# A change to a kernel

A Trainium2 kernel in raw Bass. Each change is traced through the code before it is run; then its result is given, and at the end why.

## The inputs

From the reference program:

~~~python
kernel_name = 'mk_gnn_resnorm_d4_gnn_r16_836a42'
~~~

The reference program's inputs, by name, type and shape:

~~~text
x: float32 [6250, 128]
src: int32 [100000]
dst: int32 [100000]
edge_attr_10: float32 [100000, 10]
edge_attr_4: float32 [100000, 4]
node_vec1: float32 [6250, 1]
L0_gnn_W_sc0: float32 [32, 32]
L0_gnn_W_sc1: float32 [32, 32]
L0_gnn_W_l10: float32 [32, 32]
L0_gnn_W_l11: float32 [32, 32]
L0_gnn_W_l20: float32 [64, 32]
L0_gnn_W_l21: float32 [64, 32]
L0_gnn_W_fc1: float32 [10, 100]
L0_gnn_W_fc2: float32 [100, 128]
L1_gnn_W_msg: float32 [128, 128]
L1_gnn_b_msg: float32 [128]
L1_gnn_W_att: float32 [256, 1]
L1_gnn_b_att: float32 [1]
L1_gnn_W_ih: float32 [384, 128]
L1_gnn_b_ih: float32 [384]
L1_gnn_W_hh: float32 [384, 128]
L1_gnn_b_hh: float32 [384]
L1_gnn_gamma: float32 [128]
L1_gnn_beta: float32 [128]
L2_gnn_W0: float32 [128, 128]
L2_gnn_b0: float32 [128]
L2_gnn_cw0: float32 [4]
L2_gnn_cb0: float32 [1]
L2_gnn_a0: float32 [1]
L2_gnn_g0: float32 [128]
L2_gnn_be0: float32 [128]
L2_gnn_blank0: float32 [128]
L2_gnn_W1: float32 [128, 128]
L2_gnn_b1: float32 [128]
L2_gnn_cw1: float32 [4]
L2_gnn_cb1: float32 [1]
L2_gnn_a1: float32 [1]
L2_gnn_g1: float32 [128]
L2_gnn_be1: float32 [128]
L2_gnn_blank1: float32 [128]
L3_gnn_enc_W: float32 [128, 128]
L3_gnn_enc_b: float32 [128]
L3_gnn_Wl0: float32 [256, 128]
L3_gnn_bl0: float32 [256]
L3_gnn_Wr0: float32 [256, 128]
L3_gnn_Wl1: float32 [256, 256]
L3_gnn_bl1: float32 [256]
L3_gnn_Wr1: float32 [256, 256]
L3_gnn_Wl2: float32 [256, 256]
L3_gnn_bl2: float32 [256]
L3_gnn_Wr2: float32 [256, 256]
L3_gnn_Wl3: float32 [128, 256]
L3_gnn_bl3: float32 [128]
L3_gnn_Wr3: float32 [128, 256]
L3_gnn_g0: float32 [256]
L3_gnn_b0: float32 [256]
L3_gnn_g1: float32 [256]
L3_gnn_b1: float32 [256]
L3_gnn_g2: float32 [256]
L3_gnn_b2: float32 [256]
L3_gnn_dec_W: float32 [128, 128]
L3_gnn_dec_b: float32 [128]
~~~

## The kernel

This version passes the check below. Parts that the changes do not touch are left out, as marked.

~~~python
import itertools
import math
from contextlib import ExitStack
import concourse.bass as bass
from concourse import mybir
F32 = mybir.dt.float32
I32 = mybir.dt.int32
F16 = mybir.dt.float16
BF16 = mybir.dt.bfloat16
ALU = mybir.AluOpType
ACT = mybir.ActivationFunctionType
DVE_E = mybir.EngineType.DVE
PE_E = mybir.EngineType.PE
ACT_E = mybir.EngineType.Activation
SP_E = mybir.EngineType.SP
P = 128
N_NODES = 6250
N_EDGES = 100000
BLOCKS = -(-N_NODES // P)
NP = BLOCKS * P
GROUP_TILES = 4
RING = 4
GROUPS = 196
EDGE_TILES = -(-N_EDGES // P)
TILES = GROUPS * GROUP_TILES
ITERS = GROUPS // RING
WIN = 128
REGION = 6400
# ... lines 29 to 32 left out
BASIS = 10
SLOTS = 4
EPS = 1e-5
WINDOWS = NP // WIN
# ... lines 37 to 40 left out
def room_for(first, end):
    nodes = expected_node(end) - expected_node(first)
    return 2 * math.ceil((nodes * (1 + 3.5 / math.sqrt(P * (end - first))) + 2) / 2)
def windows_of(first, end, narrow):
    best = {first: (0, [])}
    for to in range(first + 1, end + 1):
        best[to] = min((best[a][0] + room_for(a, to) * (to - a + 2) + 50, best[a][1] + [to])
# ... lines 48 to 64 stand in the diff
COLD_GROUPS = GROUPS - HOT_GROUPS
NEAR_NODES, LATE_FROM, LATE_TO = 2048, 1980, 3164
LATE_COLS = LATE_TO - LATE_FROM
NEAR_ENDS, NEAR_WIDTHS = windows_of(0, HOT_TILES, 30)
# ... lines 69 to 76 stand in the diff
          (HOT_TILES, DENSE_TILES, LATE_FROM, LATE_TO, range(GATE_WINDOWS, DENSE_WINDOWS), LATE_RUNS))
APART = 1 << 15
SUPERS = 2
SUPER_COLS = NEAR_NODES // SUPERS
# ... lines 81 to 83 left out
SLOT_ROWS = 2 * SLOTS + 1
HOT_WIN = 64
STACK = PARTS * PARTS * BASIS
ROUND_COLS = RING * GROUP_TILES * P
EDGE_COLS = (GROUPS + LOOK) * GROUP_TILES * P
SPLIT = 8
SPLIT_COLS = BASIS * EDGE_COLS // P // SPLIT
LEFT = 5
BUILD_TURNS = GROUPS - 6
BUILD_KEYS, KEYS = BLOCKS * max(NEAR_WIDTHS), BLOCKS * max(WIDTHS)
PAIRED = HOT_GROUPS - GROUPS // 2
UNPAIRED = [*range(PAIRED), *range(PAIRED + COLD_GROUPS, HOT_GROUPS)]
assert SPLIT * SPLIT_COLS * P == BASIS * EDGE_COLS and STACK <= P and BUILD_KEYS <= 3 * 512
assert 0 <= PAIRED and PAIRED + COLD_GROUPS <= HOT_GROUPS and BLOCKS < COLD_GROUPS
assert min(b - a for a, b in zip(HOT_CUTS, HOT_CUTS[1:])) > 1
assert MOST_TILES * P <= 2048 and KEYS <= 4 * 512
assert ITERS == BLOCKS and TILES * P >= N_EDGES and REGION >= N_NODES + WIN and CHUNK * CHUNKS == NP
def dense_width(share):
    return ALLOWED[share] + sum(WIDTHS[w] - 1 for w in SHARES[share][4]) + STAGE_COLS
def window_limits():
    rooms, least = [], []
    for share, (_, _, node, end_node, windows, runs) in enumerate(SHARES):
        last = runs[-1][0]
        before = list(itertools.accumulate((WIDTHS[w] - 1 for w in windows), initial=0))
# ... lines 108 to 114 stand in the diff
    total, done, found = sum(costs), 0, [[] for _ in range(groups)]
    for n, cost in enumerate(costs):
        found[int(done * groups / total)].append(n)
        done += cost
# ... lines 119 to 140 left out
class Scope:
# ... lines 142 to 145 left out
        self.first = Scope.BANKS[Scope.turn]
# ... lines 147 to 159 left out
    def sem(self, name):
        self.sems.append(self.nc.alloc_semaphore(f"{self.name}_{name}", self.first + len(self.sems)))
# ... lines 162 to 164 left out
class Gathers:
    def __init__(self, nc, slots):
        self.sems = [nc.alloc_semaphore(f"gathered{k}", 240 + k) for k in range(slots)]
# ... lines 168 to 175 left out
class Loads:
    count = 0
    def __init__(self, nc, name, pairs):
        self.nc, self.name, self.pairs = nc, name, pairs
        self.loaded = nc.alloc_semaphore(f"{name}_loaded", (247, 248, 249, 251, 252, 253, 254, 239, 238, 236, 233, 232)[Loads.count])
# ... lines 181 to 201 left out
def table_phase(nc, name, sources, table, ident, func=None, params=None, rhs=None, row_scale=None, clear=(), loads=None):
    K = len(sources)
    SUB = 7
    W, count = SUB * P, BLOCKS // SUB
    width = K * P if rhs is None else rhs[0].shape[-1]
    with Scope(nc, name) as s:
        stage = s.sb("stage", [P, 2, K, W])
        rows = s.sb("rows", [P, 2, SUB, width])
        turned = s.ps("turned", [P, 2, -(-SUB * width // 512) * 512])
        staged, flipped, evacuated = s.sem("staged"), s.sem("flipped"), s.sem("evacuated")
        stored = [s.sem(f"stored{c}") for c in range(2)]
# ... lines 213 to 218 left out
        def _(act):
            def body(i, c):
# ... lines 221 to 229 left out
                ins.then_inc(staged, 1)
            looped_pairs(act, count, body)
        @block.tensor
        def _(pe):
            def body(i, c):
                if holds_back(i - 1):
                    pe.wait_ge(evacuated, i - 1)
                pe.wait_ge(staged, i + 1)
# ... lines 238 to 249 left out
        def _(dve):
            def body(i, c):
                if holds_back(i - 1):
                    dve.wait_ge(stored[c], (i - c) * 8)
# ... lines 254 to 264 left out
        def _(sp):
            if loads is not None:
                loads.issue(sp)
            def body(i, c):
                sp.wait_ge(evacuated, i + 1)
                sp.dma_start(table[bass.ds(i * W, W), :].rearrange("(b p) f -> p b f", p=P), rows[:, c, :, :])\
                    .then_inc(stored[c], 16)
            looped_pairs(sp, count, body)
            for c in range(2):
                sp.wait_ge(stored[c], 16 * ((count + 1 - c) // 2))
def first_table_phase(nc, X, table, rhs, row_scale, clear, weight_terms, edge_in, left, parts, terms, edges_loaded, split_stored):
    SUB = 7
    W, count = SUB * P, BLOCKS // SUB
    with Scope(nc, "tab0") as s:
        stage, rows = s.sb("stage", [P, 2, W]), s.sb("rows", [P, 2, SUB, P])
        turned = s.ps("turned", [P, 2, 1024])
        staged, flipped, evacuated = s.sem("staged"), s.sem("flipped"), s.sem("evacuated")
        first_made, rest_made, second_made, third_made = (s.sem(n) for n in ("first_made", "rest_made", "second_made", "third_made"))
        stored = [s.sem(f"stored{c}") for c in range(2)]
        block = s.block()
        @block.gpsimd
        def _(pool):
            pieces = [region[:, REGION * i // 4:REGION * (i + 1) // 4] for region in clear for i in range(4)]
            for q in range(SPLIT):
                pool.wait_ge(rest_made, q + 1)
                nc.gpsimd.tensor_copy(parts[q % 2][:, 1, :], left[q % LEFT]).then_inc(second_made, 1)
                nc.gpsimd.memset(pieces[q], 0.0)
        @block.scalar
        def _(act):
            def first_term(q):
                act.wait_ge(edges_loaded, 16 * max(q + 1, LEFT))
                if q >= 2:
                    act.wait_ge(split_stored, 16 * (q - 1))
                nc.scalar.activation(parts[q % 2][:, 0, :], left[q % LEFT], ACT.Copy).then_inc(first_made, 1)
            for i in range(max(count, SPLIT)):
                if i < count:
                    if i >= 2:
                        act.wait_ge(flipped, i - 1)
                    nc.scalar.activation(stage[:, i % 2, :], X[:, i * W:(i + 1) * W], ACT.Identity).then_inc(staged, 1)
# ... lines 304 to 306 left out
        def _(pe):
            for i in range(count):
# ... lines 309 to 311 left out
                pe.wait_ge(staged, i + 1)
# ... lines 313 to 317 left out
        def _(dve):
            def evacuate(i):
                c = i % 2
                if i >= 2:
                    dve.wait_ge(stored[c], 16 * (i // 2))
# ... lines 323 to 342 left out
        def _(sp):
# ... lines 344 to 346 left out
            for i in range(max(count, SPLIT)):
                if i < count:
                    sp.wait_ge(evacuated, i + 1)
                    sp.dma_start(table[i * W:(i + 1) * W, :].rearrange("(b p) f -> p b f", p=P), rows[:, i % 2, :, :])\
                        .then_inc(stored[i % 2], 16)
# ... lines 352 to 357 left out
                if i + LEFT < SPLIT:
                    sp.wait_ge(edges_loaded, 16 * (i + LEFT))
                    sp.dma_start(left[i % LEFT], edge_in[:, (i + LEFT) * SPLIT_COLS:(i + LEFT + 1) * SPLIT_COLS])\
                        .then_inc(edges_loaded, 16)
            for c in range(2):
                sp.wait_ge(stored[c], 16 * ((count + 1 - c) // 2))
# ... lines 364 to 371 left out
def split_table_phase(nc, name, sources, table, params, rhs, room, clear=()):
    K, TURNS = len(sources), 4
    width = rhs[0].shape[-1]
    SUB = 4
# ... lines 376 to 378 left out
    with Scope(nc, name) as s:
        stage = s.sb("stage", [P, 3, K, SUB * P])
# ... lines 381 to 383 left out
        staged, multiplied, evacuated = s.sem("staged"), s.sem("multiplied"), s.sem("evacuated")
        first_made, second_made, third_made = s.sem("first_made"), s.sem("second_made"), s.sem("third_made")
        stored = [s.sem(f"stored{c}") for c in range(3)]
# ... lines 387 to 402 left out
        def _(act):
            def make_stage(i):
# ... lines 405 to 411 left out
                ins.then_inc(staged, 1)
            make_stage(0)
            make_stage(1)
            for i in range(count):
                if i + 2 < count:
                    make_stage(i + 2)
                if i >= 3:
                    act.wait_ge(stored[i % 3], 16 * (i // 3))
# ... lines 420 to 422 left out
        def _(pe):
            for i in range(count):
                if i >= TURNS:
                    pe.wait_ge(evacuated, i - TURNS + 1)
                pe.wait_ge(staged, i + 1)
# ... lines 428 to 449 left out
        def _(sp):
            for i in range(count):
                n, at = len(chunks[i]), chunks[i][0] * P
                sp.wait_ge(third_made, i + 1)
                sp.dma_start(table[at:at + n * P, :].rearrange("(b p) f -> p b f", p=P),
                             parts[:, i % 3, 0:n, :, :].rearrange("p b t f -> p b (t f)")).then_inc(stored[i % 3], 16)
            for c in range(3):
                sp.wait_ge(stored[c], 16 * len(range(c, count, 3)))
def norm_product_phase(nc, name, X, table, ident, eps, rhs, bias, plus=None, parts=None, rest=None, clear=(),
                       loads=None, room_free=()):
    SUB = 7
    W, count, width = SUB * P, BLOCKS // SUB, rhs.shape[-1]
    with Scope(nc, name) as s:
# ... lines 463 to 466 left out
        stage = s.sb("stage", [P, 2, W]) if plus is not None else None
        turned, back, product = s.ps("turned", [P, 2, 1024]), s.ps("back", [P, 1024]), s.ps("product", [P, 1024])
        staged, flipped, counted, aggregated = (s.sem(n) for n in ("staged", "flipped", "counted", "aggregated"))
# ... lines 470 to 472 left out
        stored = [s.sem(f"stored{c}") for c in range(2)]
        block = s.block()
        @block.gpsimd
        def _(pool):
            def add(i):
                if i >= 2:
                    pool.wait_ge(flipped, i - 1)
                nc.gpsimd.tensor_tensor(stage[:, i % 2, :], X[:, i * W:(i + 1) * W], plus[:, i * W:(i + 1) * W],
                                        ALU.add).then_inc(staged, 1)
            def first_term(i):
                c = i % 2
                if i >= 2:
                    pool.wait_ge(stored[c], 16 * (i // 2))
# ... lines 486 to 531 left out
        def _(pe):
            def turn(i):
# ... lines 534 to 536 left out
                if plus is not None:
                    pe.wait_ge(staged, i + 1)
# ... lines 539 to 569 left out
        def _(dve):
# ... lines 571 to 589 left out
            def evacuate(i):
# ... lines 591 to 597 left out
                if i >= 2 and parts is None:
                    dve.wait_ge(stored[c], 16 * (i // 2))
# ... lines 600 to 629 left out
        def _(sp):
            if loads is not None:
                loads.issue(sp)
            for i in range(count):
                c = i % 2
                into = table[i * W:(i + 1) * W, :].rearrange("(b p) f -> p b f", p=P)
                if parts is None:
                    sp.wait_ge(evacuated, i + 1)
                    sp.dma_start(into, found[:, c, :, :]).then_inc(stored[c], 16)
                else:
                    sp.wait_ge(third_made, i + 1)
                    sp.dma_start(into, parts[:, c, :, :, :].rearrange("p b t f -> p b (t f)")).then_inc(stored[c], 16)
            for c in range(2):
                sp.wait_ge(stored[c], 16 * ((count + 1 - c) // 2))
def norm_table_phase(nc, name, X, table, ident, eps, plus=None, normed_by=None, keep=True, clear=(), loads=None):
    SUB = 7
    W = SUB * P
    count = BLOCKS // SUB
    with Scope(nc, name) as s:
        stage = s.sb("stage", [P, 2, W])
# ... lines 650 to 653 left out
        staged, flipped, counted, aggregated = s.sem("staged"), s.sem("flipped"), s.sem("counted"), s.sem("aggregated")
# ... lines 655 to 657 left out
        stored = [s.sem(f"stored{b}") for b in range(2)]
# ... lines 659 to 662 left out
        def _(pool):
            def add(i, c):
# ... lines 665 to 673 left out
                ins.then_inc(staged, 1)
# ... lines 675 to 678 left out
        def _(act):
            def scaled_addend(i, c):
                if holds_back(i - 1):
                    act.wait_ge(staged, i - 1)
# ... lines 683 to 685 left out
            def normalise(i, c):
                act.wait_ge(aggregated, i + 1)
                nc.scalar.activation(sd[:, c, :], mv[:, c, :, 1], ACT.Sqrt, bias=eps[:, 0:1]).then_inc(rooted, 1)
                if holds_back(i - 1):
                    if keep:
                        act.wait_ge(flipped_back, i - 1)
                    act.wait_ge(stored[c], (i - c) * 8)
# ... lines 693 to 708 left out
        def _(pe):
            def turn(i, c):
                if holds_back(i - 1):
                    pe.wait_ge(normed, i - 1)
                pe.wait_ge(staged, i + 1)
# ... lines 714 to 760 left out
        def _(sp):
            if loads is not None:
                loads.issue(sp)
            def body(i, c):
                sp.wait_ge(normed, i + 1)
                sp.dma_start(table[bass.ds(i * W, W), :].rearrange("(b p) f -> p b f", p=P), rows[:, c, :, :])\
                    .then_inc(stored[c], 16)
            looped_pairs(sp, count, body)
            for c in range(2):
                sp.wait_ge(stored[c], 16 * ((count + 1 - c) // 2))
def batchnorm_params_phase(nc, name, items, stats, eps):
    with Scope(nc, name) as s:
        K = len(items)
# ... lines 774 to 837 left out
        self.before = tiles(extra["dst_before"])
# ... lines 839 to 851 left out
def tensor_pass(nc, gathers, name, table, width, idx, rel, iota, bases, aggs, extra):
    A = 2
    with Scope(nc, name) as s:
# ... lines 855 to 871 left out
        build = LateBuild(nc, s, *extra["build"])
        block = s.block()
        @block.sync
        def _(sp):
            sp.wait_ge(extra["split_stored"], 16 * SPLIT)
            stages = list(range(*build.part))
            for i in range(ITERS + 1):
# ... lines 879 to 882 left out
                wide = min(ROUND_COLS, EDGE_COLS - i * ROUND_COLS)
                for j in range(PARTS):
                    sp.dma_start(edge_terms[j * PARTS * BASIS:(j + 1) * PARTS * BASIS, i % 2, 0:wide],
                                 extra["edge_terms"][:, i * ROUND_COLS:i * ROUND_COLS + wide]).then_inc(terms_loaded, 16)
                for q in list(stages):
                    if build.stage_turn(q, BUILD_TURNS) < RING * (i - 1):
                        build.store(sp, stages.pop(0))
            for q in stages:
                build.store(sp, q)
# ... lines 892 to 898 stand in the diff
                h = q % RING
                if holds_back(q - RING + 1):
                    pool.wait_ge(summed, q - RING + 1)
                for t in range(GROUP_TILES):
                    at = q * GROUP_TILES + t
                    nc.gpsimd.indirect_dma_start(
                        rows[:, h, t, :], None, table, bass.IndirectOffsetOnAxis(ap=idx[:, at:at + 1], axis=0)
                    ).then_inc(gathered[h], 16)
        def load_bases(engine, at, count):
            _, values = nc.values_load_multi_w_load_instructions(
                bases[0:1, bass.ds(at, count)], engines=[engine], min_val=0, max_val=N_NODES - 1,
# ... lines 910 to 1023 left out
def gate_pass(nc, gathers, name, table, idx, rel, iota_half, bases, dense, agg, extra):
# ... lines 1025 to 1029 left out
    apart = {single[k * len(single) // len(UNPAIRED)]: g for k, g in enumerate(UNPAIRED)}
# ... lines 1031 to 1033 left out
    with Scope(nc, name) as s:
# ... lines 1035 to 1046 left out
        at_ps = s.ps("at", [P, 512])
        dense_ps, gate_ps = s.ps("dense", [P, 1024]), s.ps("gate", [P, 1024])
# ... lines 1049 to 1071 left out
        def _(sp):
            for n in range(STEPS):
# ... lines 1074 to 1076 left out
                sp.dma_start(counts[:, k, :], dense[b, :, u * SUPER_COLS:(u + 1) * SUPER_COLS]).then_inc(streamed[k], 16)
# ... lines 1078 to 1302 left out
    return next(width for width, end in zip(WIDTHS, HOT_CUTS[1:]) if tile < end)
def sage_pass(nc, gathers, name, table, width, hot_tiles, supers, idx, rel, iota_half, bases, room, aggs, own, inv_count):
    A, G = width // P, GROUP_TILES
# ... lines 1306 to 1318 left out
    with Scope(nc, name) as s:
# ... lines 1320 to 1337 left out
        dense_ps = s.ps("dense", [P, -(-sage_cols // 512) * 512])
# ... lines 1339 to 1390 left out
        def _(pe):
# ... lines 1392 to 1396 left out
            def own_term(i):
# ... lines 1398 to 1400 left out
                K = len(own["sources"])
# ... lines 1402 to 1406 left out
            def dense_step(n):
                k, b, u = n % stream, n % BLOCKS, n // BLOCKS
                if b == 0 and u > 0:
                    pe.wait_ge(dense_kept, u * A)
# ... lines 1411 to 1443 left out
        def _(dve):
# ... lines 1445 to 1460 left out
            def add_up(j, start):
                r = j % 2
                dve.wait_ge(summed, j + 1)
                if j > 0:
                    dve.wait_ge(added, j * A)
# ... lines 1466 to 1489 left out
            def keep_dense(u):
                _, _, nodes, node = supers[u]
                if u > 0:
                    dve.wait_ge(dense_added, u * A)
# ... lines 1494 to 1498 left out
            def add_dense(u):
                _, _, nodes, node = supers[u]
                for a in range(A):
                    dve.wait_ge(dense_kept, u * A + a + 1)
# ... lines 1503 to 1507 left out
            nc.vector.tensor_copy(rel_half, rel[:, hot_groups * G:TILES]).then_inc(halved, 1)
# ... lines 1509 to 1525 left out
            for a in range(A):
                after_last_add(a)
    gathers.end_phase(slot_tiles)
class Far:
    def __init__(self, nc, sb):
        self.any, self.group = sb("far_any", [1, 1], I32), sb("far_group", [1, WINDOWS], I32)
        self.shift = sb("far_shift", [P, WINDOWS])
        self.gathered = nc.alloc_semaphore("far_gathered", 250)
# ... lines 1534 to 1540 stand in the diff
        base_f, delta = s.sb("base_f", [P, BASE_COLS]), s.sb("delta", [P, BASE_COLS])
        ones = s.sb("ones", [P, P])
        passed, stepped = s.sb("passed", [P, BASE_COLS, WINDOWS]), s.sb("stepped", [P, BASE_COLS, WINDOWS])
        last, none, off = s.sb("last", [P, WINDOWS]), s.sb("none", [P, WINDOWS]), s.sb("off", [P, WINDOWS])
        most, top = s.sb("most", [P, 1]), s.sb("top", [1, 1])
        free = [room[:, at:at + DENSE_TILES] for room in rooms for at in range(0, REGION - DENSE_TILES + 1, DENSE_TILES)]
# ... lines 1547 to 1555 left out
        def _(sp):
# ... lines 1557 to 1560 left out
            sp.dma_start(base_bc[:], inputs["bases"][0:1, 1:1 + GROUPS].broadcast_to([P, GROUPS])).then_inc(loaded, 16)
# ... lines 1562 to 1564 left out
            sp.dma_start(hot_room, inputs["hot_room"].broadcast_to([P, DENSE_TILES])).then_inc(loaded, 16)
            sp.dma_start(hot_least, inputs["hot_least"].broadcast_to([P, DENSE_TILES])).then_inc(loaded, 16)
            sp.dma_start(hot_base, inputs["hot_base"].broadcast_to([P, DENSE_TILES])).then_inc(loaded, 16)
            sp.dma_start(hot_width, inputs["hot_width"].broadcast_to([P, DENSE_TILES])).then_inc(loaded, 16)
# ... lines 1569 to 1572 left out
            for load in last_loads:
# ... lines 1574 to 1576 left out
        def _(dve):
            done = 0
            def after(ins):
                nonlocal done
# ... lines 1581 to 1586 stand in the diff
            nc.vector.tensor_tensor(delta[:], base_cols[:, 0, :], base_cols[:, 1, :], ALU.subtract)
            shape = [P, GROUPS, GROUP_TILES]
            after(nc.vector.tensor_tensor(rel[:, 0:TILES].rearrange("p (g t) -> p g t", t=GROUP_TILES),
                                          dst[:].rearrange("p (g t) -> p g t", t=GROUP_TILES),
                                          base_bc[:].unsqueeze(2).broadcast_to(shape), ALU.subtract))
# ... lines 1592 to 1671 left out
def far_pass(nc, far, name, kind, table, width, hot_groups, src_dram, rel, iota, bases, aggs, extra):
    tensor, gate, plain = kind == "tensor", kind == "gate", kind == "sum"
    A = 1 if gate else 2 if tensor else width // P
    T = GROUP_TILES
    before = far.gathers
    with Scope(nc, name) as s:
# ... lines 1678 to 1701 left out
        if plain:
            scaled_sums, scaled = s.sb("scaled_sums", [P, A, WIN]), s.sem("scaled")
        block = s.block()
        def windows(eng, body, group=True, start=False):
# ... lines 1706 to 1734 left out
        def _(act):
            if tensor:
                def body(w, g, _, missed):
# ... lines 1738 to 1740 left out
                    act.wait_ge(far.gathered, w * (16 * T) + before)
# ... lines 1742 to 1746 left out
            if gate:
                def body(w, g, _, missed):
                    act.wait_ge(at_made, w)
                    act.wait_ge(far.gathered, w * (16 * T) + before)
# ... lines 1751 to 1755 left out
        def _(pe):
            def body(w, g, start, missed):
# ... lines 1758 to 1770 left out
                if plain:
                    pe.wait_ge(hot_made, w)
                    pe.wait_ge(far.gathered, w * (16 * T) + before)
# ... lines 1774 to 1794 left out
        def _(dve):
# ... lines 1796 to 1800 left out
            def body(w, g, start, missed):
# ... lines 1802 to 1811 left out
                nc.vector.tensor_tensor(match[:], iota[:].unsqueeze(1).broadcast_to(shape),
                                        moved[:].unsqueeze(2).broadcast_to(shape), ALU.is_equal).then_inc(step, 1)
# ... lines 1814 to 1828 left out
                if tensor:
# ... lines 1830 to 1832 left out
                    dve.wait_ge(far.gathered, w * (16 * T) + before)
# ... lines 1834 to 1898 left out
def slot_tables_phase(nc, slot_sums, slot_idx, inv_count, ident):
    C = SLOT_ROWS
# ... lines 1901 to 2005 left out
def blank_row_phase(nc, name, blank, w_T, b_row, table):
    with Scope(nc, name) as s:
        ps, row = s.ps("ps", [1, P]), s.sb("row", [1, P])
        summed, added, stored = s.sem("summed"), s.sem("added"), s.sem("stored")
        block = s.block()
        @block.tensor
        def _(pe):
            nc.tensor.matmul(ps[:], blank, w_T, start=True, stop=True).then_inc(summed, 1)
# ... lines 2014 to 2018 left out
        def _(sp):
            sp.wait_ge(added, 1)
            sp.dma_start(table[N_NODES:N_NODES + 1, :], row[:]).then_inc(stored, 16)
            sp.wait_ge(stored, 16)
class LateBuild:
    RINGS = 3
    def __init__(self, nc, s, share, part, key, low, offsets, same, iota, dense, stages, stored, room=None):
        self.key_from, _, _, _, self.windows, self.runs = SHARES[share]
        self.part, self.first, self.end = part, self.runs[part[0]][0], self.runs[part[1] - 1][1]
        self.stored, self.offsets, self.same = stored, offsets, same
        self.nc, self.key, self.low, self.iota, self.dense, self.stages = nc, key, low, iota, dense, stages
        self.start, self.tiles = HOT_CUTS[self.first], HOT_CUTS[self.end] - HOT_CUTS[self.first]
        self.most = dense_width(share) - STAGE_COLS
        self.apart = ALLOWED[share] > 0
        keys = BLOCKS * max(WIDTHS[self.first:self.end])
        self.hot_low, self.hot_key = room if room is not None else \
            (s.sb("hot_low", [P, 2, GROUP_TILES, P], BF16), s.sb("hot_key", [P, self.RINGS, keys], BF16))
        self.counts = s.ps("counts", [P, -(-keys // 512) * 512])
# ... lines 2037 to 2043 stand in the diff
        _, values = self.nc.values_load_multi_w_load_instructions(
            self.offsets[0:1, at:at + 1], engines=[engine], min_val=0, max_val=most,
            skip_runtime_bounds_check_because="a window begins within the one before it")
        return values[0]
    def turns(self, turn, count):
        return [t for t in range(self.tiles) if t * count // self.tiles == turn]
    def ended(self, t):
        return [w - self.first for w in range(self.first, self.end) if HOT_CUTS[w + 1] - 1 == self.start + t]
    def one_hots(self, dve, t):
        late, G = self.start - self.key_from + t, GROUP_TILES
        r, c = t % self.RINGS, (t // G) % 2
        if t % G == 0:
# ... lines 2056 to 2058 left out
            self.nc.vector.tensor_tensor(self.hot_low[:, c, 0:n, :], self.iota[:, 0:P].unsqueeze(1).broadcast_to([P, n, P]),
                                         self.low[:, late:late + n].unsqueeze(2).broadcast_to([P, n, P]),
# ... lines 2061 to 2064 left out
        self.nc.vector.tensor_scalar(self.hot_key[:, r, 0:keys], self.iota[:, 0:keys], self.key[:, late:late + 1], None,
                                     ALU.is_equal).then_inc(self.key_made, 1)
    def products(self, pe, t):
        r, G = t % self.RINGS, GROUP_TILES
        w = next(w for w in range(self.first, self.end) if HOT_CUTS[w + 1] > self.start + t)
        begins, ends = self.start + t == HOT_CUTS[w], self.start + t == HOT_CUTS[w + 1] - 1
        if begins and w > self.first:
            pe.wait_ge(self.evicted, w - self.first)
        pe.wait_ge(self.low_made, t // G + 1)
# ... lines 2074 to 2081 stand in the diff
        for at in range(0, keys, 512):
            wide = min(512, keys - at)
            ins = self.nc.tensor.matmul(self.counts[:, at:at + wide], self.hot_low[:, (t // G) % 2, t % G, :],
                                        self.hot_key[:, r, at:at + wide], start=begins, stop=ends)
# ... lines 2086 to 2093 stand in the diff
        first, end, wide = *self.runs[q], WIDTHS[w]
# ... lines 2095 to 2109 stand in the diff
    def store_all(self, sp):
        for q in range(*self.part):
            self.store(sp, q)
    def store(self, sp, q):
        (first, end), n = self.runs[q], len(self.stages)
        sp.wait_ge(self.evicted, end - self.first)
# ... lines 2116 to 2123 stand in the diff
    with Scope(nc, name) as s:
        rows = s.sb("rows", [P, SUB, SLOTS, P])
        t1, t2, t3 = s.sb("t1", [P, SLOTS, P]), s.sb("t2", [P, 2, SLOTS, P]), s.sb("t3", [P, 2, P])
        acc = s.sb("acc", [P, 2, P])
# ... lines 2128 to 2137 left out
        build = LateBuild(nc, s, *late)
# ... lines 2139 to 2248 left out
def sage_phase(nc, name, means, wl, outs, stats):
    M, K = len(outs), len(means)
# ... lines 2251 to 2298 left out
def gnn_kernel(nc, inp, out):
# ... lines 2300 to 2302 left out
    with sbuf:
# ... lines 2304 to 2307 left out
        X, A, B, C, D, E = (sb(n, [P, REGION]) for n in ("x", "ra", "rb", "rc", "rd", "re"))
# ... lines 2309 to 2311 left out
        offsets = sb("offsets", [1, DENSE_TILES], I32)
        iota, ident = sb("iota", [P, WIN]), sb("ident", [P, P])
# ... lines 2314 to 2319 left out
        late_key, late_low = sb("late_key", [P, DENSE_TILES - HOT_TILES]), sb("late_low", [P, DENSE_TILES - HOT_TILES], F16)
# ... lines 2321 to 2331 left out
        hot_rel_at = (3 + SLOTS) * TILES
# ... lines 2333 to 2336 left out
        with ExitStack() as st:
# ... lines 2338 to 2345 left out
            edge_attr = D[:, 0:TILES * 4]
            first = Loads(nc, "first", [(wl1[:], inp["t_l1"]), (wsc[:], inp["t_sc"]), (wa[:], inp["t_l2a"]),
                                        (wb[:], inp["t_l2b"]), (fc1[:], inp["t_fc1"]), (fc2[:], inp["t_fc2"]),
                                        (attr_col[:], inp["attr_col"]), (iota[:], inp["iota"]),
# ... lines 2350 to 2356 stand in the diff
            keys_at = -(-BUILD_KEYS // 2)
            build_iota = C[:, 0:keys_at].bitcast(F16)
            hot_key_at = keys_at + -(-LateBuild.RINGS * BUILD_KEYS // 2)
            build_hot_key = C[:, keys_at:hot_key_at].bitcast(BF16)[:, 0:LateBuild.RINGS * BUILD_KEYS]\
# ... lines 2361 to 2370 stand in the diff
            parts = [E[:, 3 * SPLIT_COLS + k * part_words:3 * SPLIT_COLS + (k + 1) * part_words].bitcast(BF16)
                     .rearrange("p (t c) -> p t c", t=PARTS) for k in range(2)]
            terms, fc1_out = dram("edge_terms", (PARTS, BASIS * EDGE_COLS), BF16), dram("fc1_parts", (PARTS, BASIS, HID), BF16)
            flat_edges = inp["edge_in"].rearrange("k c -> (k c)").rearrange("(p c) -> p c", p=P)
# ... lines 2375 to 2379 left out
                                            for j in range(PARTS) for i in range(PARTS)])
            edges_loaded, split_stored = nc.alloc_semaphore("edges_loaded", 231), nc.alloc_semaphore("split_stored", 230)
            with ExitStack() as tables:
                key = tables.enter_context(nc.sbuf_tensor("key", [P, DENSE_TILES], F32))
# ... lines 2384 to 2390 stand in the diff
                    def _(dve):
                        nc.vector.tensor_copy(late_key[:], key[:, HOT_TILES:DENSE_TILES])
                        nc.vector.tensor_copy(late_low[:], low[:, HOT_TILES:DENSE_TILES])
                        nc.vector.tensor_copy(build_key, key[:, 0:HOT_TILES])
                        nc.vector.tensor_copy(build_low, low[:, 0:HOT_TILES])
                        nc.vector.tensor_copy(build_same, ident[:])
# ... lines 2397 to 2414 left out
            first_table_phase(nc, X, t0, wl1[:], attr_col, [A[:], B[:]], [terms_out, terms_in], flat_edges, left, parts, flat_terms,
                              edges_loaded, split_stored)
            terms_in.await_all()
            attributes.await_all()
            tensor_extra = dict(edge_in=inp["edge_in"], edge_attr=edge_attr, w_fc1=fc1[:], w_fc2=fc2[:], w_terms=fc1_stack[:],
# ... lines 2420 to 2426 stand in the diff
            node_attributes.await_all()
            with ExitStack() as st:
                def w(name, shape, dt=F32):
# ... lines 2430 to 2432 left out
                src, dst, before, high = (D[:, a * TILES:b * TILES].bitcast(I32)
                                          for a, b in ((0, 1), (1, 2), (2, 2 + SLOTS), (2 + SLOTS, 3 + SLOTS)))
                gsum, iota_half = w("gsum", [P, 2]), w("iota_half", [P, WIN], F16)
                msg = st.enter_context(ExitStack())
                wmsg, bmsg = (msg.enter_context(nc.sbuf_tensor(n, [P, P + 1], F32)) for n in ("wmsg", "bmsg"))
                gate_loads = Loads(nc, "gate", [(wmsg[:], inp["g_msg"]), (bmsg[:], inp["g_bmsg"].broadcast_to([P, P + 1])),
# ... lines 2439 to 2462 left out
        for k, (src, dst) in enumerate([(X, B), (B, B)]):
            with ExitStack() as st:
                def w(name, shape, dt=F32):
                    return st.enter_context(nc.sbuf_tensor(f"{name}{k}", shape, dt))
                keys_iota, same = w("keys_iota", [P, KEYS], F16), w("same", [P, P], BF16)
                wT, brow, vec, sc = w("swT", [P, P]), w("sb", [1, P]), w("svec", [P, 3]), w("ssc", [P, 6])
                loads = Loads(nc, f"sort{k}_weights", [(wT[:], inp[f"s_w{k}"]), (brow[:], inp[f"s_b{k}"]), (vec[:], inp[f"s_vec{k}"]),
                                               (sc[:], inp[f"s_sc{k}"].broadcast_to([P, 6])),
                                               (keys_iota[:], inp["wide_iota"])])
                t2 = dram(f"table_sort{k}", (NP, P))
                if k == 0:
                    norm_table_phase(nc, "tab20", X, t2, ident, eps, plus=B, normed_by=(scale[:, 0:1], shift[:, 0:1]),
# ... lines 2475 to 2478 left out
                with Scope(nc, f"same{k}") as s:
                    block = s.block()
                    @block.vector
                    def _(dve):
                        nc.vector.tensor_copy(same[:], ident[:])
# ... lines 2484 to 2490 stand in the diff
                add_normed_phase(nc, f"res2{k}", dst, src, A, scale[:, 0:1], shift[:, 0:1])
        with ExitStack() as st:
            def w(name, shape, dt=F32):
                return st.enter_context(nc.sbuf_tensor("sage_" + name, shape, dt))
            H = 2 * P
            iota_half = w("iota_half", [P, WIN], F16)
# ... lines 2497 to 2535 left out
                far_edges(f"pass3{k}_far", "sum", tab, width, hot_tiles // GROUP_TILES, aggs, inv_count=C)
# ... lines 2537 to 2552 left out
    at = 3 + layer * 6 + 2 * what
    return vec[:, at:at + 2]
def host_layout(inputs):
# ... lines 2556 to 2574 left out
    before = []
# ... lines 2576 to 2587 left out
    rooms, least = window_limits()
# ... lines 2589 to 2639 left out
    o["iota"] = np.tile(np.arange(WIN, dtype=f32), (P, 1))
# ... lines 2641 to 2656 left out
~~~

## The check

Each version is built for the chip and then run in the instruction-level simulator with its race detector on. The run must end, and the outputs must be finite and agree with the reference within bounds. A version can fail by a data race, a semaphore race, a deadlock, NaN or inf, wrong values, a read of memory that it has not written, or a refusal by the build. The simulator fills memory that was never written with NaN and refuses most reads of bytes that still belong to an earlier tile.

## Change 1, to the kernel above

~~~diff
--- before.py
+++ after.py
@@ -48,17 +48,18 @@
                        for a in range(max(first, to - MOST_TILES), to) if a in best and room_for(a, to) <= narrow)
     ends = best[end][1]
     return ends, [room_for(a, b) for a, b in zip([first] + ends, ends)]
-def runs_of(windows, last_node):
+def runs_of(windows, last_node, stages):
     runs, end = [], windows[-1] + 1
     while end > windows[0]:
-        first = end - 1
-        while first > windows[0] and sum(WIDTHS[first - 1:end]) - (end - first + 1) < STAGE_COLS - 1 and \
+        first, fit = end - 1, stages[len(runs) % len(stages)]
+        while first > windows[0] and sum(WIDTHS[first - 1:end]) - (end - first + 1) < fit - 1 and \
                 (runs or expected_node(HOT_CUTS[first - 1]) >= last_node - STAGE_COLS + SURELY):
             first -= 1
         runs, end = [(first, end)] + runs, first
     return runs
 MOST_TILES = 16
 STAGE_COLS = 256
+NEAR_STAGES, LATE_STAGES = (STAGE_COLS, 114), (STAGE_COLS, STAGE_COLS)
 SURELY = 45
 HOT_TILES, DENSE_TILES = 444, 552
 HOT_GROUPS = HOT_TILES // GROUP_TILES
@@ -69,8 +70,8 @@
 LATE_ENDS, LATE_WIDTHS = windows_of(HOT_TILES, DENSE_TILES, 34)
 HOT_CUTS, WIDTHS = [0] + NEAR_ENDS + LATE_ENDS, NEAR_WIDTHS + LATE_WIDTHS
 GATE_WINDOWS, DENSE_WINDOWS = len(NEAR_WIDTHS), len(WIDTHS)
-NEAR_RUNS = runs_of(range(GATE_WINDOWS), NEAR_NODES)
-LATE_RUNS = runs_of(range(GATE_WINDOWS, DENSE_WINDOWS), LATE_TO)
+NEAR_RUNS = runs_of(range(GATE_WINDOWS), NEAR_NODES, NEAR_STAGES)
+LATE_RUNS = runs_of(range(GATE_WINDOWS, DENSE_WINDOWS), LATE_TO, LATE_STAGES)
 LATE_PARTS = ((0, len(LATE_RUNS) // 2), (len(LATE_RUNS) // 2, len(LATE_RUNS)))
 ALLOWED = (0, 96)
 SHARES = ((0, HOT_TILES, 0, NEAR_NODES, range(GATE_WINDOWS), NEAR_RUNS),
@@ -108,7 +109,7 @@
         reaching = [end_node - STAGE_COLS - max(before[last - windows[0]] - at, 0) for at in before[:-1]]
         assert reaching[0] <= node
         rooms += [share * APART + ALLOWED[share] + at for at in before[:-1]]
-        assert ALLOWED[share] + before[runs[0][1] - windows[0]] < STAGE_COLS
+        assert ALLOWED[share] + before[runs[0][1] - windows[0]] < STAGE_COLS or share == 0
         least += [max(node, at) for at in reaching]
     return rooms, least
 def spread_over(costs, groups):
@@ -892,7 +893,8 @@
             sp.wait_ge(build.counted, build.tiles)
             extra["attributes"].issue(sp)
             sp.wait_ge(terms_loaded, 16 * PARTS * (ITERS + 1))
-            sp.wait_ge(build.stored[0], 16 * len(build.runs))
+            for c in range(2):
+                sp.wait_ge(build.stored[c], 16 * len(range(c, len(build.runs), 2)))
         @block.gpsimd
         def _(pool):
             for q in range(GROUPS):
@@ -1534,7 +1536,7 @@
         self.missed = sb("far_missed", [P, DENSE_TILES], BF16)
         self.gathers = 0
 def prep_phase(nc, rel, bases, offsets, key, low, hot_rel, src_idx, wide_iota, far, inputs, ident, loads, pieces, pieces_loaded,
-               last_loads, rooms):
+               last_loads, rooms, blanks):
     with Scope(nc, "prep") as s:
         dst, base_bc = s.sb("dst", [P, TILES], I32), s.sb("base_bc", [P, GROUPS], I32)
         base_cols, starts = s.sb("base_cols", [P, 2, BASE_COLS], I32), s.sb("starts", [P, WINDOWS])
@@ -1581,6 +1583,8 @@
                 done += 1
                 ins.then_inc(step, 1)
                 dve.wait_ge(step, done)
+            for blank in blanks:
+                nc.vector.memset(blank, 0.0)
             dve.wait_ge(loaded, 192)
             nc.vector.memset(ones[:], 1.0)
             nc.vector.tensor_copy(base_f[:], base_cols[:, 0, :])
@@ -2037,7 +2041,9 @@
         self.low_made, self.key_made, self.counted, self.evicted = (s.sem(n) for n in ("low_made", "key_made", "counted", "evicted"))
         self.emptied = s.sem("emptied")
     def empties(self, q):
-        return q < len(self.stages) or q == len(self.runs) - 1
+        return self.apart and q == 0 or q == len(self.runs) - 1
+    def columns(self, q):
+        return self.stages[(len(self.runs) - 1 - q) % len(self.stages)][1]
     def run_of(self, w):
         return next(q for q, (first, end) in enumerate(self.runs) if first <= w < end)
     def position(self, engine, at, most):
@@ -2074,8 +2080,8 @@
         pe.wait_ge(self.key_made, t + 1)
         keys = BLOCKS * WIDTHS[w]
         if ends and w > self.windows[0]:
-            stage = self.staged(self.run_of(w - 1) % len(self.stages))
-            offset = self.position(PE_E, HOT_CUTS[w], STAGE_COLS - 1)
+            stage = self.staged(self.run_of(w - 1))
+            offset = self.position(PE_E, HOT_CUTS[w], self.columns(self.run_of(w - 1)) - 1)
             self.nc.tensor.matmul(self.counts[:, 0:BLOCKS], self.same,
                                   stage[:, :, bass.ds(offset, 1)].rearrange("p b d -> p (b d)"),
                                   start=False, stop=False, skip_group_check=True)
@@ -2086,8 +2092,11 @@
         ins.then_inc(self.counted, 1)
     def stage_turn(self, q, count):
         return (HOT_CUTS[self.runs[q][1]] - self.start - 1) * count // self.tiles
-    def staged(self, c):
-        return self.stages[c][:, 0:NP].bitcast(F16).rearrange("p (b d) -> p b d", d=STAGE_COLS)
+    def stage_words(self, q):
+        region, wide = self.stages[(len(self.runs) - 1 - q) % len(self.stages)]
+        return region[:, 0:BLOCKS * wide // 2]
+    def staged(self, q):
+        return self.stage_words(q).bitcast(F16).rearrange("p (b d) -> p b d", d=self.columns(q))
     def evict(self, act, w):
         w, n = w + self.first, len(self.stages)
         q = self.run_of(w)
@@ -2095,15 +2104,17 @@
         if w == first and q >= n:
             act.wait_ge(self.stored[q % n], 16 * (q // n))
         act.wait_ge(self.counted, HOT_CUTS[w + 1] - self.start)
-        stage = self.staged(q % n)
+        stage = self.staged(q)
         if w == first and self.empties(q):
-            self.nc.scalar.activation(stage, self.iota[:, 0:STAGE_COLS].unsqueeze(1).broadcast_to([P, BLOCKS, STAGE_COLS]),
+            half = self.columns(q) // 2
+            self.nc.scalar.activation(self.stage_words(q).rearrange("p (b d) -> p b d", d=half),
+                                      self.iota[:, 0:half].unsqueeze(1).broadcast_to([P, BLOCKS, half]),
                                       ACT.Copy, scale=0.0).then_inc(self.emptied, 1)
             act.wait_ge(self.emptied, sum(map(self.empties, range(self.part[0], q + 1))))
         if w > self.first:
             act.wait_ge(self.evicted, w - self.first)
         placed = w > first or self.apart and w == self.windows[0]
-        at = self.position(ACT_E, HOT_CUTS[w], STAGE_COLS - wide) if placed else 0
+        at = self.position(ACT_E, HOT_CUTS[w], self.columns(q) - wide) if placed else 0
         self.nc.scalar.activation(stage[:, :, bass.ds(at, wide)],
                                   self.counts[:, 0:BLOCKS * wide].rearrange("p (d b) -> p b d", b=BLOCKS),
                                   ACT.Copy).then_inc(self.evicted, 1)
@@ -2116,8 +2127,8 @@
         if q > 0:
             sp.wait_ge(self.stored[(q - 1) % n], 16 * ((q - 1) // n + 1))
         at = self.position(SP_E, HOT_CUTS[first] + 1, self.most) if q > 0 else 0
-        sp.dma_start(self.dense[:, :, bass.ds(at, STAGE_COLS)].rearrange("b p d -> p b d"),
-                     self.staged(q % n)).then_inc(self.stored[q % n], 16)
+        sp.dma_start(self.dense[:, :, bass.ds(at, self.columns(q))].rearrange("b p d -> p b d"),
+                     self.staged(q)).then_inc(self.stored[q % n], 16)
 def sort_phase(nc, gathers, name, X, H, table, slot_idx, w, ident, stats, spread, late):
     SUB, TURNED = 7, 3
     slot_uses = [len(range(b, BLOCKS, SUB)) for b in range(SUB)]
@@ -2350,7 +2361,7 @@
                                         (X[:, 0:NP], inp["x_T"])])
             attributes = Loads(nc, "attributes", [(edge_attr, inp["edge_attr"])])
             node_attributes = Loads(nc, "node_attributes", [(C[:, 0:NP], inp["attr_row"].broadcast_to([P, NP]))])
-            dense_stored = nc.alloc_semaphore("dense_stored", 237)
+            dense_stored = [nc.alloc_semaphore(f"dense_stored{c}", at) for c, at in enumerate((237, 229))]
             late_stored = [nc.alloc_semaphore(f"late_stored{c}", 234 + c) for c in range(2)]
             t0 = dram("table_tensor", (NP, P))
             dense = [dram(f"dense{k}", (BLOCKS, P, dense_width(k)), F16) for k in range(2)]
@@ -2361,10 +2372,14 @@
                 .rearrange("p (r k) -> p r k", r=LateBuild.RINGS)
             hot_low_at = hot_key_at + GROUP_TILES * P
             build_hot_low = C[:, hot_key_at:hot_low_at].bitcast(BF16).rearrange("p (c t f) -> p c t f", c=2, t=GROUP_TILES)
-            build_key = C[:, hot_low_at:hot_low_at + HOT_TILES]
-            build_low = C[:, hot_low_at + HOT_TILES:hot_low_at + HOT_TILES + HOT_TILES // 2].bitcast(F16)
-            left_at = hot_low_at + HOT_TILES + HOT_TILES // 2
-            build_same = C[:, left_at + (LEFT - 3) * SPLIT_COLS:left_at + (LEFT - 3) * SPLIT_COLS + P // 2].bitcast(BF16)
+            build_stage = C[:, hot_low_at:REGION]
+            assert BLOCKS * NEAR_STAGES[1] // 2 <= REGION - hot_low_at
+            build_at = TILES * 4 + 2 * GROUP_TILES * P
+            build_key = D[:, build_at:build_at + HOT_TILES]
+            build_low = D[:, build_at + HOT_TILES:build_at + HOT_TILES + HOT_TILES // 2].bitcast(F16)
+            build_same = D[:, build_at + 2 * HOT_TILES:build_at + 2 * HOT_TILES + P // 2].bitcast(BF16)
+            left_at = hot_low_at
+            assert left_at + (LEFT - 3) * SPLIT_COLS <= REGION and build_at + 2 * HOT_TILES + P // 2 <= hot_rel_at
             left = [E[:, k * SPLIT_COLS:(k + 1) * SPLIT_COLS] for k in range(3)]\
                 + [C[:, left_at + k * SPLIT_COLS:left_at + (k + 1) * SPLIT_COLS] for k in range(LEFT - 3)]
             part_words = PARTS * SPLIT_COLS // 2
@@ -2384,7 +2399,7 @@
                 low = tables.enter_context(nc.sbuf_tensor("low", [P, DENSE_TILES], F32))
                 prep_phase(nc, rel, bases, offsets, key[:], low[:], hot_rel, src_idx, build_iota, far, inp, ident,
                            [first], [(left[k], flat_edges[:, k * SPLIT_COLS:(k + 1) * SPLIT_COLS]) for k in range(LEFT)],
-                           edges_loaded, [attributes], [A, B])
+                           edges_loaded, [attributes], [A, B], [E[:, 3 * SPLIT_COLS + 2 * part_words:], C[:, left_at + (LEFT - 3) * SPLIT_COLS:]])
                 with Scope(nc, "keys") as s:
                     block = s.block()
                     @block.vector
@@ -2420,7 +2435,7 @@
                                 edge_terms=terms.rearrange("t (k c) -> (t k) c", k=BASIS), split_stored=split_stored,
                                 attributes=node_attributes, room=D[:, TILES * 4:TILES * 4 + 2 * GROUP_TILES * P],
                                 build=(0, (0, len(NEAR_RUNS)), build_key, build_low, offsets, build_same, build_iota,
-                                       dense[0], [E], [dense_stored], (build_hot_low, build_hot_key)))
+                                       dense[0], [(E, NEAR_STAGES[0]), (build_stage, NEAR_STAGES[1])], dense_stored, (build_hot_low, build_hot_key)))
             tensor_pass(nc, gathers, "pass0", t0, P, src_idx, rel, iota, bases, [A, B], tensor_extra)
             far_edges("pass0_far", "tensor", t0, P, 0, [A, B], **tensor_extra)
             early.close()
@@ -2484,7 +2499,7 @@
                 blank_row_phase(nc, f"blank{k}", vec[:, 2:3], wT[:], brow[:], t2)
                 sort_phase(nc, gathers, f"sort{k}", src, A, t2, slot_idx, dict(cw=sc[:, 0:4], cb=sc[:, 4:5], a=sc[:, 5:6]), ident,
                            stats, (inv_cols, ones, C) if k == 0 else None,
-                           (1, LATE_PARTS[k], late_key, late_low, offsets, same[:], keys_iota, dense[1], [D, E],
+                           (1, LATE_PARTS[k], late_key, late_low, offsets, same[:], keys_iota, dense[1], list(zip((D, E), LATE_STAGES)),
                             late_stored))
                 batchnorm_params_phase(nc, f"bn2{k}", [(vec[:, 0:1], vec[:, 1:2], scale[:, 0:1], shift[:, 0:1])],
                                        [stats[:]], eps)
~~~

### Trace

1. The diff, hunk by hunk.
- `runs_of` takes `stages`; the column limit alternates from the last run backwards.
- `NEAR_STAGES` = (256, 114), `LATE_STAGES` = (256, 256); the runs are recut.
- One assert in `window_limits` is waived for share 0.
- `tensor_pass`: the final wait covers `stored[0]` and `stored[1]`.
- `prep_phase`: DVE memsets `blanks` before `dve.wait_ge(loaded, 192)`.
- `empties` is now `apart and q == 0 or q == last`; `columns` is new.
- `products`, `staged`, `stage_words`, `evict`, `store`: the stage buffer is chosen by `(len(runs) - 1 - q) % n`; the blanking writes fp32 words.
- `dense_stored` becomes semaphores 237 and 229.
- `build_stage` = `C[:, hot_low_at:REGION]`; `build_key`, `build_low`, `build_same` move to D; `left[3]`, `left[4]` start at `hot_low_at`.
- Blanks: tail of E, tail of C. Stage lists carry widths.

2. Sizes. BLOCKS = 49, TILES = 784. EDGE_COLS = (196 + LOOK)·512, so SPLIT_COLS = 10·EDGE_COLS/128/8 = 5·(196 + LOOK), about 985 to 1000. `STACK = PARTS·PARTS·10 <= 128` and three terms give PARTS = 3; part_words is about 1500. In E: `left[0..2]` end near 3000, `parts` near 6000, the blank covers the rest to 6400. A 256-wide stage needs 49·128 = 6272 words. The narrow stage needs 49·57 = 2793. With widest near window 30: BUILD_KEYS = 1470, keys_at = 735, hot_key_at = 735 + 2205 = 2940, hot_low_at = 3452. Room 6400 − 3452 = 2948 ≥ 2793. With width 116 it would be 2842, also fitting, so the true widths are not pinned by this; a narrower maximum only gives more room. `left_at + 2·SPLIT_COLS` ≈ 5452 ≤ 6400. Both asserts hold.

3. D layout. build_at = 3136 + 1024 = 4160; key 4160..4604, low 4604..4826, same 5048..5112; `hot_rel_at` = 7·784 = 5488. `edge_attr` is 0..3136 and `room` 3136..4160. All disjoint. The "keys" scope writes all three on DVE before `tensor_pass` reads them. Whether phases in between use D beyond 4160 is in lines left out (2397 to 2414). The gate's `src, dst, before, high` in D are written after pass0.

4. Stage parity against semaphores. The buffer is `(len−1−q) % 2`, the semaphore `q % 2`; runs q and q−2 share both. `evict` waits `stored[q % n] >= 16·(q // n)` for q ≥ 2: q = 2 waits `stored[0]` ≥ 16, the store of run 0; q = 5 waits `stored[1]` ≥ 32, run 3. `store` waits `stored[(q−1) % n] >= 16·((q−1)//n + 1)`, so one store is in flight at a time and overlapping DRAM writes are ordered. The final waits count `range(c, len, 2)` stores each. In `runs_of`, `len(runs)` equals `len−1−q` for the run being cut, so `fit` equals `columns(q)`.

5. Can a stage be overwritten while PE reads it? `products` reads the stage of run q−1 at the last tile of the first window of run q, before `counted` rises. Run q+1 rewrites that buffer only after `act.wait_ge(self.counted, HOT_CUTS[w + 1] - start)` for a later window. Matmuls complete in program order by the Trainium skill's TensorE page, so the read is finished. PE's read follows the eviction by `pe.wait_ge(self.evicted, w - self.first)`.

6. Late parts. With an even number of late runs, parity flips between D and E, consistently in both sort phases. Part 1's first window reads the stage of the run before, left by sort 0; the mapping uses `len(self.runs)` of the whole share, the same in both. Late run 1 is no longer blanked; neither is near run 0.

7. What an unblanked stage carries. `store` sends all `columns(q)` columns, while evictions fill only the placed windows. The remainder is old bytes of E, C or D viewed as F16. Are they written? E: `left[0..2]` by loads, `parts` by the first table phase (terms 0 and 1 printed, term 2 left out), tail by the new memset. C from `hot_low_at`: `left[3]`, `left[4]` by loads, then the blank to REGION. Every word has a writer, so no unwritten read. D and E in the sort phases were used earlier; D words 5112..6272 depend on omitted users such as `hot_rel` and `high`; `high` ends at 5488 and covers 4704..5488, and `hot_rel` starts at 5488. Its length is left out; 444 or 552 words would end at 5932 or 6040, short of 6272. Whether the gate phase fills D or E further is not printed.

8. Old fp32 words seen as F16 include NaN patterns: a low half-word with five exponent bits set occurs in about 1 of 32 words. They reach `dense` by DMA. Do they stay? Each later store begins at the next run's position and overwrites forward. Before the change every store was 256 wide and later runs carried stale counts, likewise overwritten. Now a 256-wide store of run q−1 leaves garbage up to start + 256; run q, if narrow, covers 114 columns from its start; run q+1 begins within run q's stage (offset ≤ 113) and is 256 wide; the last run is 256 wide and blanked. Starts rise and each start lies inside the stage before, so each column at or past the last start and below it + 256 is clean, and columns before are real counts or gaps. Gaps: "a window begins within the one before it", so evicted windows are contiguous. `least` keeps the last start ≥ `end_node − 256`, so readers of columns below NEAR_NODES see only clean data.

9. The carried column. PE reads column `offset` of the previous stage, inside the previous window by the same overlap rule, hence evicted data. Bounds: offset ≤ sum of (width − 1) ≤ 113 in a narrow run by `fit - 1`; placement `at + wide ≤ columns` follows from `sum − count < fit − 1`. In run 0, `at` is 0 for share 0; the waived assert concerns share 0, where the `fit` test is stricter. The offset tables come from omitted prep lines that use the runs.

10. Blank neighbours. The C blank begins at `left_at + 2·SPLIT_COLS`, where `left[4]` ends; the E blank begins after `parts[1]`. The concurrent loads of `left` and `build_iota` are disjoint. `node_attributes` loads `C[:, 0:NP]` after `sp.wait_ge(build.counted, build.tiles)`. That range now includes `build_stage`. Could a narrow store still be reading? SP issued the last store after waiting for run last−1's store, the final narrow run, and all stores precede the load in SP's stream. ACT's narrow evictions precede `evicted`. PE's reads precede `counted`. The last store reads E only. Closed.

11. `left` against `build_stage`: reads of `left` lie in the earlier phase. Blanking activation: fp32 output [128, 49, 128], F16 iota input with scale 0.0, legal on ScalarE; `emptied` waits sum the booleans: near 1 at the last run. Semaphore 229 collides with no printed number; `Scope.BANKS` is left out.

12. Weighing. No printed line shows a fault. Open risks: unwritten words of D in an unblanked late stage (step 7), NaN-pattern bytes passing through `store`, semaphore 229. The riskiest new access is the `node_attributes` load over `build_stage`, closed by `sp.wait_ge(self.stored[(q - 1) % n], ...)` before the last store. The forecast is a pass.

Verdict before the run: it passes the check (chance of passing: 66 in 100).

### Result

The version produced NaN or inf.

~~~text
NonfiniteError: re has 1225 nonfinite elements, 0.0762939453125%
~~~

## Trying a fix

The message names `re`, which is E, and a count of 1225 against 0.0762939453125%, so the checked view has 1,605,632 = 128·49·256 elements. That is a whole 256-wide F16 stage, as `store` hands it to its DMA. Evictions fill only their windows' columns. The rest is old content, and low halves of fp32 words from `left` or later users can have F16 exponent 31. Step 8 saw these patterns but excused them because later stores overwrite them in `dense`; the read comes first. The changed `empties` set this off: it blanks near stages only at the last run and leaves out late run 1. The message does not say which share failed. Each buffer needs finite contents before its first store. Zeroing it in `evict` at its first use covers E, the narrow C stage and the late pair; the `blanks` memsets only reach tails.

~~~diff
--- before.py
+++ after.py
@@ -2042,5 +2042,5 @@
         self.emptied = s.sem("emptied")
     def empties(self, q):
-        return self.apart and q == 0 or q == len(self.runs) - 1
+        return q < len(self.stages) or q == len(self.runs) - 1
     def columns(self, q):
         return self.stages[(len(self.runs) - 1 - q) % len(self.stages)][1]
~~~

Two consecutive runs use both buffers whatever the parity, so runs 0 and 1 zero each stage before its first store; later leftovers are finite counts. The `emptied` wait sums the same predicate and stays consistent. The blanking writes bytes that the run's evictions mostly write anyway, after the same `counted` wait, while PE reads only the other buffer. Remaining risks are a fault hidden behind this one, in the narrow offsets or in semaphore 229, and left-out ACT ordering. Chance of passing: 84 in 100.

The patched version passed the check.

The run confirms that first-use zeroing of both buffers in each share removes the nonfinite read; the patched version was not run on a chip. It does not show which share failed, which earlier writer left the patterns, nor that late run 1 needed the zeroing. The patch cures the fault for the check. It gives up the dropped first-use blanking but keeps the two near stages. By the code it leaves the `blanks` memsets redundant for the stages.

## Why change 1 failed

The deciding rule is inferred from the message: a nonfinite element in a float view that a `dma_start` reads stops the run, whether or not a later reader uses it. The lines were protected before by `q < len(self.stages)` in `empties`: each stage was zeroed at its first use, so later leftovers were finite counts. A chip would likely be unharmed (not run): later ordered stores overwrite those columns of `dense`, as they must for stale counts.

On a chip. Only the checker objects to this; by the code and the pages no harm to the result on a chip follows (not run).

The trace in hindsight. Step 8 reached the fault and released it with "Do they stay?", testing only whether readers of `dense` see the patterns. It assumed without checking that nonfinite values count only where they are consumed, although the check lists "NaN or inf" apart from the demand that the outputs be finite. The store's own read of `self.staged(q)` was already such an access, and no change of schedule avoids it.

Step 7's "Every word has a writer" closed the unwritten read and nothing more: for part of those words the writer wrote fp32, and the reader takes F16. Step 6 noted that near run 0 is no longer blanked, but not that near run 1, the first use of the other buffer, gets no zeroing either.

Step 12 listed "NaN-pattern bytes passing through `store`" as an open risk and ranked the `node_attributes` load above it. That load stands unchanged in the patched version. Its "No printed line shows a fault" was false: the new `empties` line shows it. Step 9's "In run 0, `at` is 0 for share 0" holds only for the first window of that run; the later ones are placed by `position`.

To carry over. When a change drops the zeroing of a reused buffer that is later copied whole under another dtype, check what the leftover bytes decode to in that dtype at the copy itself. Having been written, or being overwritten downstream, does not make them finite for this check.
